# A change to a kernel

A Trainium2 kernel in Tile for eight cores. Each change is traced through the code before it is run; then its result is given, and at the end why.

## The inputs

From the reference program:

~~~python
kernel_name = 'mk_decoder_preln_d1_seqx_r4_18d151'
~~~

The reference program's inputs, by name, type and shape, before any split over the cores:

~~~text
x: bfloat16 [2, 512, 256]
ctx_512: bfloat16 [2, 1024, 128]
L0_attn_Wq: bfloat16 [256, 256]
L0_attn_Wkv: bfloat16 [128, 256]
L0_attn_Wproj: bfloat16 [256, 256]
L0_xattn_Wq: bfloat16 [256, 1024]
L0_xattn_Wk: bfloat16 [128, 1024]
L0_xattn_Wv: bfloat16 [128, 1024]
L0_xattn_Wo: bfloat16 [1024, 256]
L0_xattn_bo: bfloat16 [256]
L0_ffn_gate_weight: bfloat16 [32, 256]
L0_ffn_e_score_correction_bias: bfloat16 [32]
L0_ffn_experts_gate_up: bfloat16 [32, 256, 256]
L0_ffn_experts_down: bfloat16 [32, 256, 128]
L0_ffn_shared_gate_w: bfloat16 [256, 256]
L0_ffn_shared_up_w: bfloat16 [256, 256]
L0_ffn_shared_down_w: bfloat16 [256, 256]
~~~

## The kernel

This version passes the check below.

~~~python
from contextlib import ExitStack
import numpy as np
import ml_dtypes
from concourse import bass, mybir
F32 = mybir.dt.float32
BF = mybir.dt.bfloat16
HF = mybir.dt.float16
FR = mybir.dt.float32r
ACT = mybir.ActivationFunctionType
ALU = mybir.AluOpType
AX = mybir.AxisListType
CORES = ("core_a", "core_b", "hbm")
def input_shard_spec():
    return {
        "x": ("core_a", None, None),
        "ctx_512": ("core_a", None, None),
        "L0_ffn_experts_gate_up": (CORES, None, None),
        "L0_ffn_experts_down": (CORES, None, None),
    }
def _tables():
    p = np.arange(128)
    identity = np.eye(128, dtype=np.float32)
    k, q = p[:, None], p[None, :]
    own = np.where(k <= q, 0.0, -30000.0)
    halo = np.where(k > q, 0.0, -30000.0)
    bf = np.concatenate([identity, own, halo], 1).astype(ml_dtypes.bfloat16)
    theta = 1.0 / 10000.0 ** (np.arange(0, 16, 2, dtype=np.float32) / 16)
    def cs(pos):
        f = np.outer(pos.astype(np.float32), theta)
        return (
            np.concatenate([np.cos(f), np.cos(f)], 1),
            np.concatenate([-np.sin(f), np.sin(f)], 1),
        )
    co, so = cs(p + 128)
    ch, sh = cs(p)
    cos = np.concatenate([np.tile(co, (1, 20)), np.tile(ch, (1, 4))], 1)
    sin = np.concatenate([np.tile(so, (1, 20)), np.tile(sh, (1, 4))], 1)
    hf = np.concatenate([identity, cos, sin], 1).astype(np.float16)
    valid = np.zeros((128, 4), np.float32)
    valid[:, 0] = -30000.0
    return bf, hf, valid
def kernel(tc, ins, outs):
    nc = tc.nc
    out = outs[0]
    bf_np, hf_np, valid_np = _tables()
    bf_dram = nc.inline_tensor(bf_np, name="const_bf")
    hf_dram = nc.inline_tensor(hf_np, name="const_hf")
    valid_dram = nc.inline_tensor(valid_np, name="const_valid")
    PE, DVE, ACTE = mybir.EngineType.PE, mybir.EngineType.DVE, mybir.EngineType.Activation
    def after(later, earlier, why="order"):
        tc.add_manual_dep(
            later.ins, earlier.ins.name, mybir.DependencyInfo(mybir.DependencyClass.NoSync, mybir.DependencyReason.DATA), reason=why
        )
    with (
        tc.sbuf_pool(name="sb", bufs=1) as sb,
        tc.sbuf_pool(name="wk", bufs=3) as wk,
        tc.psum_pool(name="ps", bufs=1) as ps,
        ExitStack() as es,
    ):
        def bank(tag="p", dtype=F32):
            return ps.tile([128, 512 if dtype in (F32, FR) else 1024], dtype, tag=tag, bufs={"p": 2, "t": 1, "acc": 1}[tag], name="bank_" + tag)
        def bank2(dtype=F32):
            return ps.tile([128, 2, 512 if dtype == F32 else 1024], dtype, tag="S", bufs=2, name="bank2")
        order = ExitStack()
        order.enter_context(tc.manual_schedule(engines={PE, DVE, ACTE}))
        onesb = sb.tile([128, 512], BF, name="onesb")
        nc.vector.memset(onesb[:], 1.0)
        zrow = sb.tile([1, 512], HF, name="zrow")
        nc.vector.memset(zrow[:], 0.0)
        pid = nc.vector.partition_id()
        cbf = sb.tile([128, 384], BF, name="cbf")
        nc.sync.dma_start(out=cbf[:, 0:128], in_=bf_dram[:, 0:128])
        def load(name, src, shape, eng, dtype=BF):
            t = sb.tile(shape, dtype, name=name)
            eng.dma_start(out=t[:], in_=src)
            return t
        wqn = load("wqn", ins["L0_attn_Wq"].rearrange("(c p) i -> p c i", p=128), [128, 2, 256], nc.scalar)
        wkvn = load("wkvn", ins["L0_attn_Wkv"][:, :], [128, 256], nc.sync)
        xb = load("xb", ins["x"].rearrange("b (k p) c -> p (b k) c", p=128), [128, 4, 256], nc.scalar)
        chf = sb.tile([128, 896], HF, name="chf")
        idb, ownm, halom = cbf[:, 0:128], cbf[:, 128:256], cbf[:, 256:384]
        idh, cos, sin = chf[:, 0:128], chf[:, 128:512], chf[:, 512:896]
        nc.scalar.dma_start(out=chf[:], in_=hf_dram[:, :])
        nc.sync.dma_start(out=cbf[:, 128:384], in_=bf_dram[:, 128:384])
        hball = load("hball", valid_dram[:, :], [128, 4], nc.sync, F32)
        ctx = load("ctx", ins["ctx_512"].rearrange("b (p c) d -> p (b c) d", p=128), [128, 8, 128], nc.sync)
        gun = load("gun", ins["L0_ffn_experts_gate_up"].rearrange("e (c p) h -> p e c h", p=128), [128, 4, 2, 256], nc.sync)
        dnn = load("dnn", ins["L0_ffn_experts_down"].rearrange("e (c p) i -> p e c i", p=128), [128, 4, 2, 128], nc.sync)
        wpn = load("wpn", ins["L0_attn_Wproj"].rearrange("(c p) i -> p c i", p=128), [128, 2, 256], nc.sync)
        wkn = load("wkn", ins["L0_xattn_Wk"][:, :], [128, 1024], nc.sync)
        wqx = load("wqx", ins["L0_xattn_Wq"].rearrange("(c p) i -> p c i", p=128), [128, 2, 1024], nc.sync)
        sgn = load("sgn", ins["L0_ffn_shared_gate_w"].rearrange("(c p) i -> p c i", p=128), [128, 2, 256], nc.sync)
        sun = load("sun", ins["L0_ffn_shared_up_w"].rearrange("(c p) i -> p c i", p=128), [128, 2, 256], nc.sync)
        sdn = load("sdn", ins["L0_ffn_shared_down_w"].rearrange("(c p) i -> p c i", p=128), [128, 2, 256], nc.sync)
        xoh = sb.tile([128, 2, 256], BF, name="xoh")
        xo, xh = xoh[:, 0, :], xoh[:, 1, :]
        hb = sb.tile([128, 1], F32, name="hb")
        eps = sb.tile([128, 2], F32, name="eps")
        nc.gpsimd.memset(eps[:, 0:1], 1e-5)
        nc.gpsimd.memset(eps[:, 1:2], 1e-18)
        nc.scalar.preload_act_table_set("natural_log_exp_and_others")
        idr = sb.tile([128, 128], FR, name="idr")
        nc.gpsimd.tensor_copy(out=idr[:], in_=idb)
        idr = idr[:]
        qkpad = sb.tile([128, 6, 4, 32], HF, name="qkpad")
        nc.gpsimd.memset(qkpad[:], 0.0)
        vaug = sb.tile([128, 2, 4, 17], HF, name="vaug")
        nc.gpsimd.memset(vaug[:, :, :, 16:17], 1.0)
        v = sb.tile([128, 8, 16, 65], HF, name="v")
        nc.gpsimd.memset(v[:, :, :, 64:65], 1.0)
        wv = load("wv", ins["L0_xattn_Wv"][:, :], [128, 1024], nc.gpsimd, FR)
        bo = load("bo", ins["L0_xattn_bo"][:].unsqueeze(0), [1, 256], nc.gpsimd)
        gwn = load("gwn", ins["L0_ffn_gate_weight"][:, :], [32, 256], nc.gpsimd)
        wo = load("wo", ins["L0_xattn_Wo"].rearrange("(c p) i -> p c i", p=128), [128, 8, 256], nc.gpsimd, FR)
        ebias = load("ebias", ins["L0_ffn_e_score_correction_bias"][:].partition_broadcast(128), [128, 32], nc.gpsimd)
        def cp(dst, src):
            nc.vector.tensor_copy(out=dst, in_=src)
        def acp(dst, src):
            nc.scalar.copy(out=dst, in_=src)
        def transposes(dst, blocks, eng, ident=None, tag="p"):
            pt = bank(tag, {id(idh): HF, id(idr): FR}.get(id(ident), BF))
            ident = idb if ident is None else ident
            n = 0
            for s in blocks:
                w = s.shape[0]
                nc.tensor.transpose(pt[:, n : n + w], s, ident[0:w, 0:w])
                n += w
            if callable(eng):
                eng(dst, pt[:, 0:n])
            else:
                for (e, lo, hi), d in zip(eng, dst):
                    e(d, pt[:, lo:hi])
        ctxT = sb.tile([128, 1024], FR, name="ctxT")
        wkT = sb.tile([128, 8, 128], FR, name="wkT")
        wpT = sb.tile([128, 2, 256], FR, name="wpT")
        mine = sb.tile([128, 4, 768], BF, name="mine")
        oall = sb.tile([128, 8, 256], BF, name="oall")
        every = sb.tile([128, 8, 4 * 768], BF, name="every")
        gwT = sb.tile([128, 2, 32], BF, name="gwT")
        shg = sb.tile([128, 2, 512], BF, name="shg")
        shd = sb.tile([128, 2, 256], BF, name="shd")
        def vunit2(*units):
            b = bank2()
            for j, (kc, half) in enumerate(units):
                nc.tensor.matmul(b[:, j, :], lhsT=ctxT[:, kc * 128 : kc * 128 + 128], rhs=wv[:, half * 512 : half * 512 + 512], start=True, stop=True)
            for j, (kc, half) in enumerate(units):
                acp(v[:, kc, half * 8 : half * 8 + 8, 0:64], b[:, j, :].rearrange("p (h d) -> p h d", d=64))
        def vhalfunit(kc, half, eng, tag="t", behind=None):
            b = bank(tag)
            mm = nc.tensor.matmul(b[:], lhsT=ctxT[:, kc * 128 : kc * 128 + 128], rhs=wv[:, half * 512 : half * 512 + 512], start=True, stop=True)
            if behind is not None:
                after(mm, behind)
            eng(v[:, kc, half * 8 : half * 8 + 8, 0:64], b[:].rearrange("p (h d) -> p h d", d=64))
        def ctx_t(eng, tag):
            transposes(ctxT[:], [ctx[:, c, :] for c in range(8)], eng, tag=tag)
        def mine_gu(e, eng, tag):
            transposes(
                mine[:, e : e + 2, 0:512],
                [gun[:, e + i, f, c * 128 : c * 128 + 128] for i in range(2) for c in range(2) for f in range(2)],
                lambda d, s: eng(d, s.rearrange("p (e f) -> p e f", e=2)),
                tag=tag,
            )
        def mine_dn(eng, tag):
            transposes(
                mine[:, :, 512:768],
                [dnn[:, e, c, :] for e in range(4) for c in range(2)],
                lambda d, s: eng(d, s.rearrange("p (e f) -> p e f", e=4)),
                tag=tag,
            )
        def wk_t(eng, tag):
            transposes(wkT[:].rearrange("p c f -> p (c f)"), [wkn[:, c * 128 : c * 128 + 128] for c in range(8)], eng, tag=tag)
        def wp_t(eng, tag):
            transposes(wpT[:].rearrange("p c f -> p (c f)"), [wpn[:, o, c * 128 : c * 128 + 128] for c in range(2) for o in range(2)], eng, tag=tag)
        def gw_t(eng, tag):
            transposes(gwT[:].rearrange("p c f -> p (c f)"), [gwn[:, c * 128 : c * 128 + 128] for c in range(2)], eng, tag=tag)
        def shg_t(eng, tag):
            transposes(
                shg[:].rearrange("p s f -> p (s f)"), [w[:, s, c * 128 : c * 128 + 128] for s in range(2) for c in range(2) for w in (sgn, sun)], eng, tag=tag
            )
        def shd_t(eng, tag):
            transposes(shd[:].rearrange("p s f -> p (s f)"), [sdn[:, o, s * 128 : s * 128 + 128] for s in range(2) for o in range(2)], eng, tag=tag)
        def stats(src, name):
            n = len(src)
            mv = sb.tile([128, n, 2], F32, name=name + "mv")
            st = sb.tile([128, n, 6], F32, name=name + "st")
            for i in range(n):
                nc.vector.bn_stats(out=st[:, i, :], in_=src[i])
            for i in range(n):
                nc.vector.bn_aggr(out=mv[:, i, :], in_=st[:, i, :])
            return mv
        acc = bank("acc")
        def warm(n):
            for _ in range(n):
                nc.tensor.matmul(acc[:], lhsT=onesb[:, 0:128], rhs=onesb[:], start=True, stop=True)
        warm(6)
        wqkvT = sb.tile([128, 2, 384], BF, name="wqkvT")
        wt = bank("p", BF)
        for c in range(2):
            for i, w in enumerate((wqn[:, 0], wqn[:, 1], wkvn[:])):
                nc.tensor.transpose(wt[:, c * 384 + i * 128 : c * 384 + i * 128 + 128], w[:, c * 128 : c * 128 + 128], idb)
        acp(wqkvT[:].rearrange("p c f -> p (c f)"), wt[:, 0:768])
        blk = pid % 4
        cp(xoh[:, 0:1, :], xb[:, bass.ds(blk, 1), :])
        cp(xoh[:, 1:2, :], xb[:, bass.ds((pid + 3) % 4, 1), :])
        xT0 = sb.tile([128, 2, 2, 128], BF, name="xT0")
        xt = bank("p", BF)
        for i, t in enumerate((xo, xh)):
            for c in range(2):
                nc.tensor.transpose(xt[:, i * 256 + c * 128 : i * 256 + c * 128 + 128], t[:, c * 128 : c * 128 + 128], idb)
        cp(xT0[:].rearrange("p i c t -> p (i c t)"), xt[:, 0:512])
        sums = bank("t")
        for c in range(2):
            nc.tensor.matmul(sums[0:1, 0:256], lhsT=onesb[:, 0:1], rhs=xT0[:, :, c, :], start=c == 0, stop=c == 1)
        mrow = sb.tile([1, 256], HF, name="mrow")
        nc.vector.tensor_scalar(out=mrow[:], in0=sums[0:1, 0:256], scalar1=-1.0 / 256.0, scalar2=None, op0=ALU.mult)
        csum_p = bank("p")
        for c in range(2):
            nc.tensor.matmul(csum_p[0:1, 0:384], lhsT=onesb[:, 0:1], rhs=wqkvT[:, c, :], start=c == 0, stop=c == 1)
        csum = sb.tile([1, 384], HF, name="csum")
        acp(csum[:], csum_p[0:1, 0:384])
        qkv = bank("p")
        parts = ((0, 320, 0, 0), (320, 384, 1, 256), (384, 448, 0, 320), (448, 512, 1, 320))
        nc.tensor.matmul(qkv[:], lhsT=zrow[:, 0:128], rhs=zrow[:], start=True, stop=False)
        for lo, hi, i, w0 in parts:
            for c in range(2):
                nc.tensor.matmul(qkv[:, lo:hi], lhsT=xT0[:, i, c, :], rhs=wqkvT[:, c, w0 : w0 + hi - lo], start=False, stop=False)
        for n, (lo, hi, i, w0) in enumerate(parts):
            nc.tensor.matmul(qkv[:, lo:hi], lhsT=mrow[:, i * 128 : i * 128 + 128], rhs=csum[:, w0 : w0 + hi - lo], start=False, stop=n == 3)
        mv = stats([xo, xh], "l1")
        lnrs = sb.tile([128, 4, 2], F32, name="lnrs")
        nc.scalar.activation(out=lnrs[:, 0, :], in_=mv[:, :, 1], func=ACT.Ln, bias=eps[:, 0:1])
        nc.scalar.activation(out=lnrs[:, 1, :], in_=lnrs[:, 0, :], func=ACT.Exp, scale=0.5)
        nc.scalar.activation(out=lnrs[:, 2, :], in_=lnrs[:, 0, :], func=ACT.Exp, scale=-0.5)
        sd, rs1 = lnrs[:, 1, :], lnrs[:, 2, :]
        epsd = sb.tile([128, 24], F32, name="epsd")
        for lo, hi, b in ((0, 20, 0), (20, 24, 1)):
            nc.vector.tensor_scalar(out=epsd[:, lo:hi], in0=sd[:, b : b + 1].to_broadcast([128, hi - lo]), scalar1=1e-6, scalar2=None, op0=ALU.mult)
        nc.vector.tensor_copy(out=hb[:], in_=hball[:, bass.ds(blk, 1)])
        t1 = sb.tile([128, 24, 16], HF, name="t1")
        t2 = sb.tile([128, 24, 16], HF, name="t2")
        qk3 = sb.tile([128, 24, 16], HF, name="qk3")
        cos3, sin3 = (a.rearrange("p (h d) -> p h d", d=16) for a in (cos, sin))
        sq = sb.tile([128, 384], F32, name="sq")
        nc.scalar.square(out=sq[:], in_=qkv[:, 0:384])
        ss = sb.tile([128, 24], F32, name="ss")
        acp(qk3[:].rearrange("p h d -> p (h d)"), qkv[:, 0:384])
        nc.vector.reduce_sum(out=ss[:], in_=sq[:].rearrange("p (h d) -> p h d", d=16), axis=AX.X)
        nc.scalar.activation(out=ss[:], in_=ss[:], func=ACT.Ln, bias=eps[:, 1:2])
        nc.scalar.activation(out=ss[:], in_=ss[:], func=ACT.Exp, scale=0.5)
        nc.vector.tensor_mul(out=t1[:], in0=qk3[:], in1=cos3)
        nc.vector.tensor_mul(out=t2[:, :, 0:8], in0=qk3[:, :, 8:16], in1=sin3[:, :, 0:8])
        nc.vector.tensor_mul(out=t2[:, :, 8:16], in0=qk3[:, :, 0:8], in1=sin3[:, :, 8:16])
        nc.vector.tensor_add(out=t1[:], in0=t1[:], in1=t2[:])
        nc.vector.tensor_add(out=ss[:], in0=ss[:], in1=epsd[:])
        rn = sb.tile([128, 24], HF, name="rn")
        with nc.allow_low_precision("norms scale fp16 operands"):
            nc.vector.reciprocal(out=rn[:], in_=ss[:])
        nc.vector.tensor_mul(
            out=qkpad[:, 0:4, :, 0:16].rearrange("p r g d -> p g r d"),
            in0=t1[:, 0:16, :].rearrange("p (g r) d -> p g r d", r=4),
            in1=rn[:, 0:16].rearrange("p (g r) -> p g r", r=4).unsqueeze(3).to_broadcast([128, 4, 4, 16]),
        )
        nc.vector.tensor_mul(
            out=qkpad[:, 4:6, :, 0:16].rearrange("p b g d -> p (b g) d"),
            in0=t1[:, 16:24, :],
            in1=rn[:, 16:24].unsqueeze(2).to_broadcast([128, 8, 16]),
        )
        for b in range(2):
            nc.scalar.activation(
                out=vaug[:, b, :, 0:16], in_=qkv[:, 384 + 64 * b : 448 + 64 * b].rearrange("p (g d) -> p g d", d=16), func=ACT.Copy, scale=rs1[:, b : b + 1]
            )
        qkT = sb.tile([128, 768], HF, name="qkT")
        P1 = sb.tile([128, 2, 4, 512], HF, tag="PA", name="P1")
        def mask(s, b):
            m = (ownm, halom)[b].unsqueeze(1).to_broadcast([128, 4, 128])
            for t in s:
                nc.tensor.matmul(t, lhsT=idb, rhs=m, start=True, stop=False)
            return s
        def score1(s, b, gp, whole):
            for j in range(2):
                g = gp * 2 + j
                nc.tensor.matmul(
                    s[j], lhsT=qkT[32 * g : 32 * g + 16, 512 + b * 128 : 640 + b * 128], rhs=qkT[32 * g : 32 * g + 16, 0:512], start=False, stop=True
                )
            for d, t in [(P1[:, b, gp * 2 : gp * 2 + 2, :], whole)] if whole is not None else [(P1[:, b, gp * 2 + j, :], s[j]) for j in range(2)]:
                nc.scalar.activation(out=d, in_=t, func=ACT.Exp, scale=0.25, bias=(0.0 if b == 0 else hb[:, 0:1]))
        def pair():
            w = bank2()
            return [w[:, 0, :], w[:, 1, :]], w[:]
        s0, w0 = pair()
        s1, w1 = pair()
        mask(s0, 0)
        mask(s1, 1)
        ctx_t(acp, "t")
        wk_t(acp, "p")
        warm(3)
        vhalfunit(0, 0, acp, "t")
        transposes(qkT[:], [qkpad[:, j, :, :].rearrange("p g d -> p (g d)") for j in range(6)], cp, idh)
        vhalfunit(1, 0, acp, "p")
        warm(1)
        score1(s0, 0, 0, w0)
        score1(s1, 1, 0, w1)
        vhalfunit(2, 0, cp, "t")
        vhalfunit(3, 0, cp, "p")
        s2, w2 = pair()
        mask(s2, 0)
        score1(s2, 0, 1, w2)
        vhalfunit(4, 0, cp, "t")
        s3, w3 = pair()
        mask(s3, 1)
        score1(s3, 1, 1, w3)
        wp_t(cp, "p")
        l1 = sb.tile([128, 16], F32, name="l1")
        yn = sb.tile([128, 256], FR, name="yn")
        yT = sb.tile([128, 256], FR, name="yT")
        def attend(y, gp, b):
            if b == 0:
                nc.tensor.matmul(y[:, 0:136], lhsT=zrow[:, 0:128], rhs=zrow[:, 0:136], start=True, stop=False)
            for g in (gp * 2, gp * 2 + 1):
                for r in range(4):
                    h = g * 4 + r - gp * 8
                    nc.tensor.matmul(
                        y[:, h * 17 : h * 17 + 17], lhsT=P1[:, b, g, r * 128 : r * 128 + 128], rhs=vaug[:, b, g, :], start=False, stop=b == 1 and h == 7
                    )
        def normalise(gp, y):
            y3 = y[:, 0:136].rearrange("p (h d) -> p h d", d=17)
            nc.vector.reciprocal(out=l1[:, gp * 8 : gp * 8 + 8], in_=y3[:, :, 16])
            nc.vector.tensor_mul(
                out=yn[:, gp * 128 : gp * 128 + 128].rearrange("p (h d) -> p h d", d=16),
                in0=y3[:, :, 0:16],
                in1=l1[:, gp * 8 : gp * 8 + 8].unsqueeze(2).to_broadcast([128, 8, 16]),
            )
            transposes(yT[:, gp * 128 : gp * 128 + 128], [yn[:, gp * 128 : gp * 128 + 128]], cp, idr)
        y0 = bank("p")
        attend(y0, 0, 0)
        attend(y0, 0, 1)
        vhalfunit(5, 0, cp, "t")
        y1 = bank("p")
        attend(y1, 1, 0)
        normalise(0, y0)
        warm(2)
        attend(y1, 1, 1)
        vunit2((6, 0), (7, 0))
        normalise(1, y1)
        vunit2((0, 1), (1, 1))
        pr = bank("p")
        for c in range(2):
            nc.tensor.matmul(pr[:, 0:256], lhsT=yT[:, c * 128 : c * 128 + 128], rhs=wpT[:, c, :], start=c == 0, stop=c == 1)
        warm(2)
        x1 = sb.tile([128, 256], F32, name="x1")
        nc.vector.tensor_add(out=x1[:], in0=pr[:, 0:256], in1=xo)
        mv = stats([x1[:]], "l2")
        mine_gu(0, cp, "t")
        rs = sb.tile([128, 2], F32, name="rs")
        nc.scalar.activation(out=rs[:, 0:1], in_=mv[:, 0, 1:2], func=ACT.Ln, bias=eps[:, 0:1])
        nc.scalar.activation(out=rs[:, 1:2], in_=rs[:, 0:1], func=ACT.Exp, scale=-0.5)
        xn2 = sb.tile([128, 256], HF, name="xn2")
        nc.vector.tensor_scalar(out=xn2[:], in0=x1[:], scalar1=mv[:, 0, 0:1], scalar2=rs[:, 1:2], op0=ALU.subtract, op1=ALU.mult)
        xn2T = sb.tile([128, 256], HF, name="xn2T")
        warm(2)
        transposes(xn2T[:], [xn2[:, c * 128 : c * 128 + 128] for c in range(2)], cp, idh)
        qT = sb.tile([128, 8, 128], FR, name="qT")
        qx = sb.tile([128, 16, 128], FR, name="qx")
        def query(hp0, n, e):
            b = bank("p")
            for i in range(n):
                hp = hp0 + i
                for c in range(2):
                    nc.tensor.matmul(
                        b[:, i * 128 : i * 128 + 128], lhsT=wqx[:, c, hp * 128 : hp * 128 + 128], rhs=xn2T[:, c * 128 : c * 128 + 128], start=c == 0, stop=c == 1
                    )
            e(qT[:, hp0 : hp0 + n, :].rearrange("p h t -> p (h t)"), b[:, 0 : n * 128])
        query(0, 2, cp)
        vunit2((2, 1), (3, 1))
        P2 = [sb.tile([128, 8, 4, 128], HF, tag="PB" if i == 0 else "PA", name=f"P2_{i}") for i in range(2)]
        o2 = sb.tile([128, 16, 64], FR, name="o2")
        oT = sb.tile([128, 8, 128], FR, name="oT")
        l2 = sb.tile([128, 16], F32, name="l2")
        def absorb(G, odd, e, tag):
            b = bank(tag)
            for i in range(2):
                hp = G * 2 + i
                nc.tensor.matmul(
                    b[:, i * 128 : i * 128 + 128], lhsT=wkT[64 * odd : 64 * odd + 64, hp, :], rhs=qT[64 * odd : 64 * odd + 64, hp, :], start=True, stop=True
                )
            e(qx[:, G * 4 + odd * 2 : G * 4 + odd * 2 + 2, :].rearrange("p h t -> p (h t)"), b[:, 0:256])
        slots = (0, 2, 1, 3)
        def scores(G, j):
            s = bank2()
            for i in range(2):
                k0 = (j * 2 + i) * 128
                nc.tensor.matmul(
                    s[:, i, :], lhsT=ctxT[:, k0 : k0 + 128], rhs=qx[:, G * 4 : G * 4 + 4, :].rearrange("p h t -> p (h t)"), start=True, stop=True
                )
            return nc.scalar.activation(
                out=P2[G % 2][:, 2 * j : 2 * j + 2].rearrange("p k h t -> p k (h t)"), in_=s[:], func=ACT.Exp, scale=0.125, bias=0.0
            )
        def pv(G, b, j):
            if j == 0:
                nc.tensor.matmul(b[:, 0:260], lhsT=zrow[:, 0:128], rhs=zrow[:, 0:260], start=True, stop=False)
            for kc in (2 * j, 2 * j + 1):
                for h in range(4):
                    p = P2[G % 2][:, kc, slots.index(h), :]
                    nc.tensor.matmul(b[:, h * 65 : h * 65 + 65], lhsT=p, rhs=v[:, kc, G * 4 + h, :], start=False, stop=kc == 7 and h == 3)
        def finish_norm(G, b):
            p3 = b[:, 0:260].rearrange("p (h d) -> p h d", d=65)
            nc.vector.reciprocal(out=l2[:, G * 4 : G * 4 + 4], in_=p3[:, :, 64])
            nc.vector.tensor_mul(
                out=o2[:, G * 4 : G * 4 + 4, :], in0=p3[:, :, 0:64], in1=l2[:, G * 4 : G * 4 + 4].unsqueeze(2).to_broadcast([128, 4, 64])
            )
        def finish_turn(G):
            transposes(
                oT[:, G * 2 : G * 2 + 2, :].rearrange("p h t -> p (h t)"),
                [o2[:, 2 * hp : 2 * hp + 2, :].rearrange("p h d -> p (h d)") for hp in (G * 2, G * 2 + 1)],
                cp,
                idr,
                tag="t",
            )
        def finish_out(G):
            if G == 0:
                nc.tensor.matmul(acc[:, 0:256], lhsT=onesb[0:1, 0:128], rhs=bo[:], start=True, stop=False)
            for hp in (G * 2, G * 2 + 1):
                nc.tensor.matmul(acc[:, 0:256], lhsT=oT[:, hp, :], rhs=wo[:, hp, :], start=False, stop=hp == 7)
        absorb(0, 0, cp, "p")
        absorb(0, 1, acp, "t")
        query(2, 4, cp)
        vunit2((4, 1), (5, 1))
        query(6, 2, acp)
        mine_gu(2, cp, "t")
        pb = [None] * 4
        turns = {0: (1, 0), 1: (1, 1), 3: (2, 0), 4: (2, 1), 7: (3, 0), 8: (3, 1)}
        for n in range(16):
            G, j = divmod(n, 4)
            scores(G, j)
            if n == 0:
                vhalfunit(6, 1, cp, "p")
            if n >= 2:
                g, jj = divmod(n - 2, 4)
                if jj == 0:
                    pb[g] = bank("p")
                pv(g, pb[g], jj)
                if jj == 3:
                    finish_norm(g, pb[g])
            if n >= 6 and n % 4 == 2:
                finish_turn(n // 4 - 1)
            if n >= 7 and n % 4 == 3:
                finish_out(n // 4 - 1)
            if n in turns:
                absorb(*turns[n], cp, "t")
            if n == 1:
                mine_dn(cp, "t")
                cc = es.enter_context(tc.collective(replica_groups=[list(range(8))], shared_outs=[every[:], oall[:]], sems=2))
                inc = cc.remote_dma_broadcast_einops(every[:], mine[:].rearrange("p e f -> p (e f)"), remote_sem=cc.sems[0], repeat="R p f -> S p R f")
                cc.wait_inc(cc.sems[0], inc, acquire=[every[:]])
            if n == 2:
                vhalfunit(7, 1, cp, "t")
        pv(3, pb[3], 2)
        pv(3, pb[3], 3)
        finish_norm(3, pb[3])
        finish_turn(3)
        finish_out(3)
        order.close()
        gw_t(acp, "t")
        shg_t(acp, "t")
        shd_t(acp, "t")
        x2 = sb.tile([128, 256], F32, name="x2")
        nc.vector.tensor_add(out=x2[:], in0=acc[:, 0:256], in1=x1[:])
        mv = stats([x2[:]], "l3")
        nc.scalar.activation(out=rs[:, 0:1], in_=mv[:, 0, 1:2], func=ACT.Ln, bias=eps[:, 0:1])
        nc.scalar.activation(out=rs[:, 1:2], in_=rs[:, 0:1], func=ACT.Exp, scale=-0.5)
        dummy = sb.tile([128, 1], F32, name="dummy")
        nc.scalar.activation(out=dummy[:], in_=rs[:, 1:2], func=ACT.Silu)
        rs = rs[:, 1:2]
        xhl = sb.tile([128, 2, 256], HF, name="xhl")
        xf = sb.tile([128, 256], F32, name="xf")
        for d in (xhl[:, 0, :], xf[:]):
            nc.vector.tensor_scalar(out=d, in0=x2[:], scalar1=mv[:, 0, 0:1], scalar2=rs[:, 0:1], op0=ALU.subtract, op1=ALU.mult)
        nc.vector.tensor_sub(out=xhl[:, 1, :], in0=xf[:], in1=xhl[:, 0, :])
        xT = sb.tile([128, 2, 2, 128], HF, name="xT")
        for i in range(2):
            transposes(xT[:, i].rearrange("p c t -> p (c t)"), [xhl[:, i, c * 128 : c * 128 + 128] for c in range(2)], cp, idh)
        lg = bank()
        for n in range(4):
            nc.tensor.matmul(lg[:, 0:32], lhsT=xT[:, n // 2, n % 2, :], rhs=gwT[:, n % 2, :], start=n == 0, stop=n == 3)
        sc = sb.tile([128, 32], F32, name="sc")
        nc.scalar.activation(out=sc[:], in_=lg[:, 0:32], func=ACT.Tanh, scale=0.5)
        nc.vector.tensor_scalar(out=sc[:], in0=sc[:], scalar1=0.5, scalar2=0.5, op0=ALU.mult, op1=ALU.add)
        sfc = sb.tile([128, 32], F32, name="sfc")
        nc.vector.tensor_add(out=sfc[:], in0=sc[:], in1=ebias[:])
        gs = sb.tile([128, 8], F32, name="gs")
        nc.vector.reduce_max(out=gs[:], in_=sfc[:].rearrange("p (g e) -> p g e", e=4), axis=AX.X)
        top = sb.tile([128, 2, 8], F32, name="top")
        nc.vector.max(out=top[:, 0, :], in_=gs[:])
        nc.vector.tensor_scalar(out=gs[:], in0=gs[:], scalar1=top[:, 0, 3:4], scalar2=None, op0=ALU.is_ge)
        nc.vector.tensor_mul(
            out=sfc[:].rearrange("p (g e) -> p g e", e=4),
            in0=sfc[:].rearrange("p (g e) -> p g e", e=4),
            in1=gs[:].unsqueeze(2).to_broadcast([128, 8, 4]),
        )
        nc.vector.max(out=top[:, 1, :], in_=sfc[:])
        cw = sb.tile([128, 32], F32, name="cw")
        wsum = sb.tile([128, 1], F32, name="wsum")
        nc.vector.scalar_tensor_tensor(out=cw[:], in0=sfc[:], scalar=top[:, 1, 5:6], in1=sc[:], op0=ALU.is_ge, op1=ALU.mult, accum_out=wsum[:])
        nc.vector.tensor_scalar(out=wsum[:], in0=wsum[:], scalar1=1e-20, scalar2=0.4, op0=ALU.add, op1=ALU.mult)
        nc.vector.reciprocal(out=wsum[:], in_=wsum[:])
        ch = sb.tile([128, 32], HF, name="ch")
        gate_last = nc.vector.tensor_scalar(out=ch[:], in0=cw[:], scalar1=wsum[:, 0:1], scalar2=None, op0=ALU.mult)
        acc = bank("acc")
        ne = 34
        for e0 in range(0, ne, 4):
            n = min(4, ne - e0)
            gu = bank2()
            for i in range(n):
                e = e0 + i
                w = every[:, e // 4, (e % 4) * 768 : (e % 4) * 768 + 512] if e < 32 else shg[:, e - 32, :]
                for f in range(2):
                    for c in range(2):
                        nc.tensor.matmul(
                            gu[:, f, i * 128 : i * 128 + 128], lhsT=w[:, c * 256 + f * 128 : c * 256 + f * 128 + 128], rhs=xT[:, 0, c, :], start=c == 0, stop=c == 1
                        )
            sg = wk.tile([128, 512], HF, name="sg")
            nc.scalar.activation(out=sg[:, 0 : n * 128], in_=gu[:, 0, 0 : n * 128], func=ACT.Silu)
            hm = wk.tile([128, 512], HF, name="hm")
            if e0 < 12:
                us = wk.tile([128, 512], HF, name="us")
                nc.scalar.copy(out=us[:], in_=gu[:, 1, :])
                um = nc.vector.tensor_mul(out=hm[:], in0=us[:], in1=sg[:])
            else:
                um = nc.vector.tensor_mul(out=hm[:, 0 : n * 128], in0=gu[:, 1, 0 : n * 128], in1=sg[:, 0 : n * 128])
            after(um, gate_last)
            if e0 < 32:
                cbp = bank()
                for i in range(n):
                    nc.tensor.matmul(cbp[:, i * 128 : i * 128 + 128], lhsT=ch[:, e0 + i : e0 + i + 1].to_broadcast([128, 128]), rhs=idh, start=True, stop=True)
                cb = wk.tile([128, 512], HF, name="cb")
                nc.scalar.copy(out=cb[:], in_=cbp[:])
                hc = wk.tile([128, 512], HF, name="hc")
                nc.vector.tensor_mul(out=hc[:], in0=hm[:], in1=cb[:])
            else:
                hc = hm
            for i in range(n):
                e = e0 + i
                w = every[:, e // 4, (e % 4) * 768 + 512 : (e % 4) * 768 + 768] if e < 32 else shd[:, e - 32, :]
                nc.tensor.matmul(acc[:, 0:256], lhsT=hc[:, i * 128 : i * 128 + 128], rhs=w, start=e == 0, stop=e == ne - 1)
        o = sb.tile([128, 256], BF, name="o")
        nc.vector.tensor_add(out=o[:], in0=acc[:, 0:256], in1=x2[:])
        inc = cc.remote_dma_broadcast_einops(oall[:], o[:], remote_sem=cc.sems[1], repeat="R p f -> S p R f")
        cc.wait_inc(cc.sems[1], inc, acquire=[oall[:]])
        es.pop_all().close()
        nc.sync.dma_start(out=out.rearrange("b t c -> (b t) c").rearrange("(r p) c -> p r c", p=128), in_=oall[:])
~~~

## The check

Each version is built for the chip and then run in the instruction-level simulator with its race detector on. The run must end, and the outputs must be finite and agree with the reference within bounds. A version can fail by a data race, a semaphore race, a deadlock, NaN or inf, wrong values, a read of memory that it has not written, or a refusal by the build. The simulator fills memory that was never written with NaN and refuses most reads of bytes that still belong to an earlier tile. Tile gives a tile its slot at its first write; tiles of one tag take their slots in the order in which the code first writes them, while other ready work may be reordered; a deadlock over slots is found when the kernel is built. The race detector takes semaphore waits and drains, with what follows from them, as order. Queue order serves between TensorE's matmuls and transposes, except in the row-tile case below; on another engine it does not order a compute instruction's write after an earlier compute instruction's read, whatever the distance. It also counts as data races, when nothing orders them, two engines on one PSUM bank and 32-partition quadrant, reads included; two matmuls from different row tiles of one tiling mode into one bank and quadrant; and two Pool instructions in which different Q7 cores both read or both write the same 16 partitions, the cores being counted from each operand's start partition. A wait on an engine's compute instruction covers its earlier compute instructions. Most reads of SBUF or PSUM bytes last written under another tensor's name are refused, padding included.

## Change 1, to the kernel above

~~~diff
--- before.py
+++ after.py
@@ -292,12 +292,11 @@
         mask(s0, 0)
         mask(s1, 1)
         ctx_t(acp, "t")
-        wk_t(acp, "p")
-        warm(3)
+        warm(4)
         vhalfunit(0, 0, acp, "t")
         transposes(qkT[:], [qkpad[:, j, :, :].rearrange("p g d -> p (g d)") for j in range(6)], cp, idh)
         vhalfunit(1, 0, acp, "p")
-        warm(1)
+        warm(2)
         score1(s0, 0, 0, w0)
         score1(s1, 1, 0, w1)
         vhalfunit(2, 0, cp, "t")
@@ -342,7 +341,7 @@
         attend(y1, 1, 1)
         vunit2((6, 0), (7, 0))
         normalise(1, y1)
-        vunit2((0, 1), (1, 1))
+        wk_t(acp, "t")
         pr = bank("p")
         for c in range(2):
             nc.tensor.matmul(pr[:, 0:256], lhsT=yT[:, c * 128 : c * 128 + 128], rhs=wpT[:, c, :], start=c == 0, stop=c == 1)
@@ -357,7 +356,7 @@
         xn2 = sb.tile([128, 256], HF, name="xn2")
         nc.vector.tensor_scalar(out=xn2[:], in0=x1[:], scalar1=mv[:, 0, 0:1], scalar2=rs[:, 1:2], op0=ALU.subtract, op1=ALU.mult)
         xn2T = sb.tile([128, 256], HF, name="xn2T")
-        warm(2)
+        vunit2((0, 1), (1, 1))
         transposes(xn2T[:], [xn2[:, c * 128 : c * 128 + 128] for c in range(2)], cp, idh)
         qT = sb.tile([128, 8, 128], FR, name="qT")
         qx = sb.tile([128, 16, 128], FR, name="qx")
~~~

### Trace

1. Hunks in order.
   - Hunk 1: `wk_t(acp, "p")` leaves its place after `ctx_t`; `warm(3)` becomes `warm(4)` and `warm(1)` becomes `warm(2)`. It touches the "p" slots, `acc` and `wkT`.
   - Hunk 2: `vunit2((0, 1), (1, 1))` is replaced by `wk_t(acp, "t")`. It touches the one "t" bank, `wkT` and ACT order.
   - Hunk 3: `warm(2)` before the `xn2T` transposes becomes `vunit2((0, 1), (1, 1))`. It touches an "S" slot, `v[:, 0:2, 8:16, 0:64]` and ACT order.

2. Does any reader of `wkT` come before its new writer? The only reader is `absorb`, with `lhsT=wkT[64 * odd : 64 * odd + 64, hp, :]`, and its first call is `absorb(0, 0, cp, "p")`, after `query(0, 2, cp)`. The new `wk_t` is traced before `pr`, so all 8×128 columns of `wkT` are written beforehand under the same name, and the copy on ACT gives PE a tracked dependency.

3. Is the moved transpose legal in "t"? `ident` is None, so `bank` gets BF: [128, 1024] bf16 is 2048 bytes, one bank. Eight blocks of 128 columns fill columns 0 to 1023. The output dtype equals that of `wkn`, and `ctx_t(acp, "t")` has the same form. ScalarE reads PSUM at any dtype and writes FR to SBUF. No shape changes.

4. "t" has one slot, and PE, DVE and ACT keep code order here. Can it cycle?
   - Before `wk_t` the last "t" tile is `vhalfunit(5, 0, cp, "t")`, released by a DVE copy that precedes `normalise(0, y0)`. So the PE transposes wait only on an earlier DVE instruction and on the `wkn` DMA.
   - The next "t" tile is `mine_gu(0, cp, "t")`. Its PE transposes wait for the ACT copy of `wk_t`. That copy stands on ACT after the two copies of `vunit2((6, 0), (7, 0))` and before the `Ln` on `mv`, so it needs nothing from `stats` or from `mine_gu`.
   - On DVE the `mine_gu` copy precedes the `xn2` `tensor_scalar`; its chain runs back to that ACT copy and ends. Every edge points backwards in code.

5. "p" has two slots. After `qkv` the order is now the `qkT` transposes, `vhalfunit(1, 0)`, `vhalfunit(3, 0)`, `wp_t`, `y0`, `y1`, and so on. `qkv` is last read by the two `vaug` activations, traced before `mask`. The `qkT` copy on DVE frees its bank without needing a later p tile. With `y0` and `y1` both live, the transposes of `normalise(0, y0)` take the bank that the preceding multiply has read out. One tile fewer only shifts which bank is used.

6. "S" has two slots of two banks. The sequence at the moved call is `s2`, `s3`, `vunit2` (6,7), `vunit2` (0,1), `vunit2` (2,3). The (0,1) unit takes the slot of `s3`, released by the gp=1, b=1 `Exp` on ACT, far earlier. The (2,3) unit takes that of (6,7), released by its ACT copies. `scores(0, 0)` still finds its slot released by earlier ACT copies. Total banks: 2 + 1 + 1 + 4 = 8, unchanged.

7. Does the later place of `vunit2((0, 1), (1, 1))` stall its own inputs? On PE it stands between the `mine_gu` transposes and the `xn2T` transposes; its operands `ctxT` and `wv` are long ready. Its ACT copies follow `Ln` and `Exp` on `rs`, so `xn2` does not wait on them. `xn2T` needs `xn2` on DVE, which needs that `Exp` and the `mine_gu` copy, all earlier.

8. Is `v` written before it is read? Half 1 of chunks 0 and 1 holds heads 8 to 15, first read by `pv(2, ...)` at n = 10. The (kc, 1) cover is still (0,1), (2,3), (4,5), 6 and 7; nothing is dropped.

9. Warm counts: the extra `warm` matmuls write `acc` with `start=True` and nothing reads them. `finish_out(0)` begins with `start=True`, clearing the bits of the bank on all quadrants, and comes later on PE. The Trainium skill's PSUM page states that matmuls complete in program order, so the removed `warm(2)` carried no wait that `acc` needs.

10. Bank conflicts by row tile: the moved matmuls have K = 128. The `absorb` pair at partitions 0 and 64 still goes to "p" and "t", with a copy between successive "t" uses. The `score1` row tiles at 32·g stay in separate banks of "S", with an `Exp` between reuses.

11. No fault remains. The riskiest new access is the `wk_t` transposes in the sole "t" bank, closed by the `vhalfunit(5, 0, cp, "t")` copy before them and the ACT copy ahead of `Ln` after them. The forecast is a pass.

Verdict before the run: it passes the check (chance of passing: 95 in 100).

### Result

The version passed the check.

## Why change 1 passed

A near version read memory that it had not written, or went out of bounds:

~~~text
concourse.bass_interp.WorkerFailure: Worker process crashed during simulation: 1 (exit code 1), 2 (exit code 1), 3 (exit code 1), 4 (exit code 1), 5 (exit code 1), 6 (exit code 1), 7 (exit code 1), 8 (exit code 1)
Worker 1 raised RuntimeError: Attempt to read data for sbuf tensor v_154 (id: 29) accessed memory that's partially uninitialized
(The other workers' errors are in this exception's `raised`, and on stderr.)
~~~

From that version to this one:

~~~diff
--- before.py
+++ after.py
@@ -357,5 +357,5 @@
         nc.vector.tensor_scalar(out=xn2[:], in0=x1[:], scalar1=mv[:, 0, 0:1], scalar2=rs[:, 1:2], op0=ALU.subtract, op1=ALU.mult)
         xn2T = sb.tile([128, 256], HF, name="xn2T")
-        warm(2)
+        vunit2((0, 1), (1, 1))
         transposes(xn2T[:], [xn2[:, c * 128 : c * 128 + 128] for c in range(2)], cp, idh)
         qT = sb.tile([128, 8, 128], FR, name="qT")
~~~

The place most easily broken is the coverage of `v`. The change takes `vunit2((0, 1), (1, 1))` out from before `pr` and puts `wk_t(acp, "t")` there. Only the line that replaces `warm(2)` before the `xn2T` transposes writes those values again. That call writes `v[:, kc, 8:16, 0:64]` for chunks 0 and 1; the Pool memset writes only column 64. No other call covers those two chunks in half 1: the rest are (2, 1), (3, 1), (4, 1), (5, 1), (6, 1) and (7, 1).

The near version keeps `warm(2)` there, so the block is never written. The first reader is `pv(2, pb[2], 0)` at n = 10, whose `rhs=v[:, kc, G * 4 + h, :]` takes 65 columns: 64 unwritten and one set to 1. That agrees with "sbuf tensor v_154" and "partially uninitialized" in the message. The reading instruction is not named, but only `pv` reads `v`, and the one line in which the two versions differ supplies the missing write. The deciding rule, from the check, is that a read of memory never written is refused.

In this version the copies come on ACT well before n = 10. The moved `wk_t` also holds: `wkT` is complete before `absorb(0, 0, cp, "p")`, and the only "t" bank is freed by the copy of `vhalfunit(5, 0, cp, "t")`.

On a chip. No chip run of this version is shown, and a pass in the simulator leaves that open.

The trace in hindsight. The forecast was right. Step 8 decided it: it recounted the half 1 cover of `v` and put the first read at n = 10, in `pv(2, ...)`. The last step ranked the `wk_t` transposes in the "t" bank as riskiest, while the near version shows the re-added `vunit2` to be the line everything hung on; step 8 had already closed that. The pass settles, for the build and the simulator, that the slot orders of "t", "p" and "S" argued in steps 4 to 6 do not deadlock; it does not show which bank each tile took.

To carry over. When a call that fills part of a buffer is moved among filler matmuls, list every call that writes that buffer by chunk and half, and confirm that each part is written before its own first read; a memset of one column does not make the rest written.
